# A change to a kernel

A Trainium2 kernel in raw Bass. Each change is traced through the code before it is run; then its result is given, and at the end why.

## The inputs

From the reference program:

~~~python
kernel_name = 'mk_sandwich_d1_jaxref_r8_51b853'
_drawn_inputs = setup_inputs
def setup_inputs(seed: int=0):
    np.random.seed(seed)
    _w = jnp.asarray
    def _L0_attn_setup():
        import jax, jax.numpy as jnp
        import numpy as np
        import math
        D_MODEL = 128
        NUM_HEADS = 16
        D_HEAD = D_MODEL // NUM_HEADS
        BATCH = 4
        SEQ = 256
        def _trunc_normal(key, shape, sd):
            return sd * jax.random.truncated_normal(key, -3.0, 3.0, shape, dtype=jnp.float32)
        key = jax.random.key(seed)
        kx, kq, kk, kv, ko = jax.random.split(key, 5)
        sd = (2.0 / (NUM_HEADS * D_HEAD + D_MODEL)) ** 0.5
        x = jax.random.normal(kx, (BATCH, SEQ, D_MODEL), dtype=jnp.float32)
        WQ = _trunc_normal(kq, (NUM_HEADS, D_HEAD, D_MODEL), sd)
        WK = _trunc_normal(kk, (NUM_HEADS, D_HEAD, D_MODEL), sd)
        WV = _trunc_normal(kv, (NUM_HEADS, D_HEAD, D_MODEL), sd)
        WO = _trunc_normal(ko, (NUM_HEADS, D_MODEL, D_HEAD), sd)
        return {'x': x, 'WQ': WQ, 'WK': WK, 'WV': WV, 'WO': WO}
    _L0_attn_in = _L0_attn_setup()
    def _L0_ffn_setup():
        import jax, jax.numpy as jnp
        import numpy as np
        E, D, F = (8, 128, 512)
        B, S = (4, 256)
        def _layernorm(x, g, b, eps=1e-05):
            mu = jnp.mean(x, axis=-1, keepdims=True)
            var = jnp.var(x, axis=-1, keepdims=True)
            return (x - mu) * jax.lax.rsqrt(var + eps) * g + b
        key = jax.random.key(seed)
        ks = jax.random.split(key, 5)
        return {'input_features': jax.random.normal(ks[0], (B, S, D), jnp.float32), 'centroids': jax.random.normal(ks[1], (E, D), jnp.float32) * 0.1, 'ln_g': jnp.ones((E, D), jnp.float32), 'ln_b': jnp.zeros((E, D), jnp.float32), 'w1': jax.random.normal(ks[2], (E, F, D), jnp.float32) * (1.0 / np.sqrt(D).astype(np.float32)), 'b1': jnp.zeros((E, F), jnp.float32), 'w2': jax.random.normal(ks[3], (E, D, F), jnp.float32) * (1.0 / np.sqrt(F).astype(np.float32)), 'b2': jnp.zeros((E, D), jnp.float32)}
    _L0_ffn_in = _L0_ffn_setup()
    _d = {'L0_attn_x': _L0_attn_in['x'], 'L0_attn_WQ': _L0_attn_in['WQ'], 'L0_attn_WK': _L0_attn_in['WK'], 'L0_attn_WV': _L0_attn_in['WV'], 'L0_attn_WO': _L0_attn_in['WO'], 'L0_ffn_centroids': _L0_ffn_in['centroids'], 'L0_ffn_ln_g': _L0_ffn_in['ln_g'], 'L0_ffn_ln_b': _L0_ffn_in['ln_b'], 'L0_ffn_w1': _L0_ffn_in['w1'], 'L0_ffn_b1': _L0_ffn_in['b1'], 'L0_ffn_w2': _L0_ffn_in['w2'], 'L0_ffn_b2': _L0_ffn_in['b2']}
    _x0 = _d['L0_attn_x']
    _d['L0_attn_x'] = jax.random.normal(jax.random.fold_in(jax.random.key(seed), 1), (16, 256, 128), dtype=_x0.dtype)
    del _x0
    return _d
def setup_inputs(seed=0):
    import zlib
    import numpy as np
    out = dict(_drawn_inputs(seed))
    spreads = {'L0_ffn_ln_g': (1.0, 0.2),
     'L0_ffn_ln_b': (0.0, 0.368),
     'L0_ffn_b1': (0.0, 0.375),
     'L0_ffn_b2': (0.0, 0.271)}
    factors = {}
    for name, (base, spread) in spreads.items():
        noise = np.random.default_rng([zlib.crc32(name.encode()), seed]).standard_normal(out[name].shape)
        drawn = base * np.exp(spread * noise) if base else spread * noise
        out[name] = jnp.asarray(drawn.astype(out[name].dtype))
    for name, factor in factors.items():
        out[name] = (out[name] * factor).astype(out[name].dtype)
    return out
~~~

## The kernel

This version passes the check below. Parts that the changes do not touch are left out, as marked.

~~~python
from contextlib import ExitStack
import numpy as np
import concourse.bass as bass
from concourse import mybir
ALU = mybir.AluOpType
ACT = mybir.ActivationFunctionType
AX_X = mybir.AxisListType.X
F32 = mybir.dt.float32
BF16 = mybir.dt.bfloat16
I32 = mybir.dt.int32
U32 = mybir.dt.uint32
P = 128
EPS = 1e-5
NEG = -1e30
class Nth:
# ... lines 16 to 19 left out
    def times(self, a, b=0):
        return a * self.k + b
    def turns(self, ring, a, b=0):
        return a * (self.k // ring) + b
    def slot(self, ring):
        return self.k % ring
    def follows(self, n):
        return self.k >= n
    def pick(self, table, width=1, step=1, b=0):
        at = self.times(step, b)
        return table[:, at:at + width]
def sandwich_kernel(nc, x, attn_w, w1x, w2t, b2, cent_t, out):
    B, SEQ, D = x.shape
    NH = 16
    DH = D // NH
    E = w1x.shape[0]
    F = w2t.shape[1] // E
    NT = B * SEQ // P
    FC = F // P
    FX = F + 2 + FC
    assert w1x.shape[2] == FX
    NG = NH // 4
    SCALE = float(DH) ** -0.5
    ST = NT + E - 1
    TOK, GATE, EPSV, BIAS, RSTD, GAIN = range(D, D + 6)
    ROW = D + 6
    CAP = (NT + 1) * P
    BASE = P * P
    assert (E - 1) * (NT + 1) + NT - P <= 2 * P
    assert D == P and SEQ == 2 * P and B % 2 == 0
    RING = 3
    UB, XR, OR, WR, ZR = 3, 14, 4, 4, 4
# ... lines 52 to 56 left out
    with ExitStack() as ctx:
        def sb(name, shape, dt=F32):
            return ctx.enter_context(nc.sbuf_tensor(name, shape, dt))
        def ps(name, shape, dt=F32):
            return ctx.enter_context(nc.psum_tensor(name, shape, dt))
        def sem(name):
            return ctx.enter_context(nc.semaphore(name))
        wat = sb("wat", [P, 4, D])
        w1s = sb("w1s", [P, WR, FX])
        w2_tab = sb("w2_tab", [P, E * FC * D])
        b2_tab = sb("b2_tab", [P, E * D])
        cent = sb("cent", [P, E])
        ident = sb("ident", [P, P])
        identb = sb("identb", [P, P], BF16)
        causal = sb("causal", [P, 4, P], BF16)
        before = sb("before", [P, P])
        beforeb = sb("beforeb", [P, P], BF16)
        ones = sb("ones", [P, P])
        onesb = sb("onesb", [P, P], BF16)
        mhalf = sb("mhalf", [P, NT])
        x_all = sb("x_all", [P, NT, D])
        pay = sb("pay", [P, RING, 2, ROW])
# ... lines 79 to 85 left out
        xn = sb("xn", [P, RING, 2, D])
        xnT = sb("xnT", [P, RING, SEQ])
        qkp = sb("qkp", [P, RING, 6, SEQ], BF16)
        res1 = sb("res1", [P, 2, SEQ])
        aug = sb("aug", [P, 2 * RING * NH * SEQ], BF16)
        augv = aug[:, :].rearrange("p (s r h t) -> p s r h t", s=2, r=RING, h=NH)
        qaug, kaug = augv[:, 0], augv[:, 1]
        nmf = sb("nmf", [P, RING, NH, 2])
        nmp = sb("nmp", [P, RING, 2, 2, 16], BF16)
        nmT = sb("nmT", [32, RING, 2, P], BF16)
# ... lines 96 to 103 stand in the diff
        st_ln = sb("st_ln", [P, 2, 2, 6])
# ... lines 105 to 111 left out
        wo = sb("wo", [P, D])
        centc = sb("centc", [P, E])
        fT = sb("fT", [P, 2, P])
        aff = sb("aff", [P, NT, E])
# ... lines 116 to 125 left out
        run = sb("run", [P, NT + 1, E], BF16)
        run0 = sb("run0", [P, E])
        rank = sb("rank", [P, NT, E])
# ... lines 129 to 132 left out
        cnt = sb("cnt", [P, E])
        ends = sb("ends", [P, E], I32)
# ... lines 135 to 142 left out
        def carve(table, *shapes):
            flat = table[:].rearrange("p a b c d -> p (a b c d)" if len(table.shape) == 5 else
                                      "p a b c -> p (a b c)" if len(table.shape) == 4 else "p a b -> p (a b)")
            at, views = 0, []
# ... lines 147 to 157 left out
        nh, nT, hs, zb, zf, zn, zo = carve(vaug, (2, D), (2, P), (2, FC, P), (2, D), (ZR, D), (2, D), (OR, D))
# ... lines 159 to 162 left out
        nbz = sb("nbz", [P, ZR])
# ... lines 164 to 171 stand in the diff
                 "otr_r rden_d on_d onT_r onT_d y_r y_d "
                 "ln_st ln_ag ln_ve ln_rs x2_d fT_r wo_st wo_ag wo_d cm_r cm_d am_d fT_d ar_r ar_d id_in "
                 "ln_sh chosen ex_d al_p al_d run_d pw_d pf_d pos_d total_r tl ends_d rt pads "
                 "nh_d xsT_r nT_d h_r ha_d hd_d z_r zb_d zf_d st_z agg_z ve_z rs_z nb_z zn_d zo_d").split()
# ... lines 176 to 184 left out
        STATS = [(0, 2), (2, 2 * RING), (2 * RING, 4 * RING), (4 * RING, NT // 2 + 2 * RING), (NT // 2 + 2 * RING, NT)]
        block = ctx.enter_context(nc.Block())
# ... lines 187 to 192 stand in the diff
                return S[:, p, c * P:(c + 1) * P]
# ... lines 194 to 203 left out
        def column(t, n):
            return w1s[:, t.slot(WR), F + n:F + n + 1]
        def expert(eng, t):
            return eng.value_load(t.pick(eidx)[0:1], min_val=0, max_val=E - 1)
        def at(i, stage):
            b = i.plus(stage)
            return b if 0 <= b.k <= LAST else None
        def pad(eng, experts):
            for e in experts:
                end = eng.value_load(ends[0:1, e:e + 1], min_val=e * CAP, max_val=(e + 1) * CAP - P)
                eng.dma_start(xs_dram[bass.ds(end, P), :], fill[:, :]).then_inc(s["pads"], 16)
        @block.sync
        def _(sp):
            xv = x.rearrange("b (t p) d -> p (b t) d", p=P)
            sp.dma_start(x_all[:, 0:2, :], xv[:, 0:2, :]).then_inc(s["x_in"], 16)
            sp.dma_start(wat[:, :, :], attn_w.rearrange("k p n -> p k n")).then_inc(s["w_attn"], 16)
            sp.dma_start(x_all[:, 2:2 * RING, :], xv[:, 2:2 * RING, :]).then_inc(s["x_next"], 16)
            sp.dma_start(x_all[:, 2 * RING:NT, :], xv[:, 2 * RING:NT, :]).then_inc(s["x_rest"], 16)
# ... lines 222 to 227 left out
            def parts_in(b):
                p = b.slot(RING)
                sp.wait_ge(qk_w[p], b.turns(RING, 16, 16))
                if b.follows(RING):
                    sp.wait_ge(s["st1_r"], b.times(NG, -NG * (RING - 1)))
# ... lines 233 to 240 left out
            def shift(b, half):
                p = b.slot(RING)
                sp.wait_ge(s["sh_d"], b.times(2, half + 1))
                if b.follows(RING):
                    sp.wait_ge(s["st1_r"], b.times(NG, -NG * (RING - 1)))
                sp.dma_start(qaug[SHIFT:P, p, 8 * half:8 * half + 8].rearrange("c h (q t) -> c (h q) t", t=P),
                             nmT[:, p, half]).then_inc(sh_in[half], 16)
# ... lines 248 to 256 left out
            def step(i):
# ... lines 258 to 269 left out
                if i.k == 0:
                    sp.dma_start(cent[:, :], cent_t).then_inc(s["w_cent"], 16)
# ... lines 272 to 274 left out
            sp.wait_ge(s["ends_d"], 1)
# ... lines 276 to 284 left out
            def rows_in(t):
# ... lines 286 to 290 left out
                sp.dma_start(xs[:, q], xs_dram[bass.ds(row, P), :]).then_inc(xs_in[q], 16)
# ... lines 292 to 309 left out
        def _(pool):
# ... lines 311 to 325 left out
            def low(b):
# ... lines 327 to 330 left out
                g.tensor_tensor(part(p, 2), res1[:, :, :], part(p, 1), op=ALU.subtract).then_inc(s["parts_d"], 1)
            def select(i, gr):
                v = p0[:, gr % 2, :, 0:P]
                pool.wait_ge(s["exp0"], i.times(NG, gr + 1))
                g.affine_select(out=v, in_=v, compare_op=ALU.is_ge, fill=0.0, base=0,
                                pattern=[[0, 4], [1, P]], channel_multiplier=-1).then_inc(s["sel0"], 1)
                pool.wait_ge(s["exp1"], i.times(NG, gr + 1))
# ... lines 338 to 340 left out
            def power(b, n):
                pool.wait_ge(s["ln_ve"], b.times(2, n + 1))
                if n == 0:
                    ins = g.tensor_tensor(rs_y[:, :], ve_y[:, :], mhalf[:, 0:2], op=ALU.pow)
                else:
                    ins = g.tensor_tensor(pay[:, b.slot(RING), :, RSTD:RSTD + 2], ve_x2[:, :, :],
                                          mhalf[:, 0:4].rearrange("p (t n) -> p t n", n=2), op=ALU.pow)
                ins.then_inc(s["ln_rs"], 1)
            def number(b):
                pool.wait_ge(s["x2_d"], b.times(1, 1))
                g.tensor_copy(pay[:, b.slot(RING), :, TOK].bitcast(I32), b.pick(tokid, 2, 2)).then_inc(s["id_in"], 1)
            def scatter(b, t):
# ... lines 353 to 358 left out
                g.indirect_dma_start(out=xs_dram, out_offset=bass.IndirectOffsetOnAxis(ap=pos[:, p, t:t + 1].bitcast(U32), axis=0),
                                     in_=pay[:, p, t, :], in_offset=None).then_inc(scat[p], 16)
# ... lines 361 to 363 left out
            g.memset(ones[:, :], 1.0).then_inc(s["consts"], 1)
            g.tensor_copy(identb[:, :], ident[:, :]).then_inc(s["consts"], 1)
# ... lines 366 to 374 left out
            g.iota(tokid[:, :], [[P, NT]], base=0, channel_multiplier=1).then_inc(s["ids_r"], 1)
# ... lines 376 to 384 left out
            g.iota(fill[:, TOK:TOK + 1].bitcast(I32), [[0, 1]], base=NT * P, channel_multiplier=1).then_inc(s["ids_r"], 1)
# ... lines 386 to 390 left out
            def step(i):
                t, ln, last = at(i, 0), at(i, -2), at(i, -4)
# ... lines 393 to 434 left out
        def _(act):
            a = nc.scalar
            def xnT_out(b):
                p = b.slot(RING)
# ... lines 439 to 451 stand in the diff
                a.activation(part(p, 1), res1[:, :, :], ACT.Copy).then_inc(s["mid_d"], 1)
            def shift_out(b, half):
                act.wait_ge(s["shT_r"], b.times(2, half + 1))
# ... lines 455 to 461 stand in the diff
                if b.follows(RING):
# ... lines 463 to 470 stand in the diff
                    act.wait_ge(s["pv"], i.times(NG, gr - 1))
                a.activation(p0[:, gr % 2], ST0[:, :, :], ACT.Exp, scale=SCALE).then_inc(s["exp0"], 1)
# ... lines 473 to 504 stand in the diff
                a.activation(i.pick(eneg, 2, 2), i.pick(amaxr, 2, 2), ACT.Exp, scale=-1.0).then_inc(s["ex_d"], 1)
            def normalise_x(b):
# ... lines 507 to 509 left out
                for t in (0, 1):
                    src = b.pick(x_all, 1, 2, t).rearrange("p o d -> p (o d)")
# ... lines 512 to 524 left out
            def step(i):
                t, new, nxt, old, l2, ln, last = (at(i, n) for n in (0, 3, 1, -1, -2, -3, -4))
# ... lines 527 to 529 left out
                    y_out(l2)
# ... lines 531 to 540 stand in the diff
                    exp_near(t, 1)
# ... lines 542 to 546 left out
                if ln or last:
                    affinities_and_ranks_out(i.plus(-3), ln, last)
                if t:
                    exp_far(t, 2)
                if nxt:
# ... lines 552 to 559 stand in the diff
                    onT_out(old)
# ... lines 561 to 564 left out
                if ln:
# ... lines 566 to 569 left out
            act.wait_ge(s["ends_d"], 1)
            pad(act, range(1, E, 2))
            def normalise(t):
                q = t.slot(XR)
                act.wait_ge(xs_in[q], t.turns(XR, 16, 16))
                if t.follows(2):
                    act.wait_ge(s["xsT_r"], t.times(1, -1))
                a.activation(nh[:, t.slot(2)], xs[:, q, 0:D], ACT.Identity, scale=xs[:, q, GAIN:GAIN + 1],
                             bias=xs[:, q, BIAS:BIAS + 1]).then_inc(s["nh_d"], 1)
            def apply(t):
# ... lines 580 to 583 left out
                a.activation(zn[:, p], zf[:, z], ACT.Identity, scale=rsz[:, z:z + 1], bias=nbz[:, z:z + 1])\
                    .then_inc(s["zn_d"], 1)
            def enter(t):
                p = t.slot(2)
                act.wait_ge(w1_in[t.slot(WR)], t.turns(WR, 16, 16))
# ... lines 589 to 595 stand in the diff
                act.wait_ge(s["h_r"], t.times(2, 1))
                if t.follows(2):
                    act.wait_ge(s["z_r"], t.times(1, -1))
                for c in range(NA):
                    last = a.activation(hs[:, p, c], hidden(p, c), ACT.Relu, bias=column(t, 2 + c))
# ... lines 601 to 611 left out
            tiles(act, tile_step)
# ... lines 613 to 649 stand in the diff
                if n == 0:
# ... lines 651 to 669 left out
            def scores_near(i, gr):
# ... lines 671 to 673 left out
                if i.k > 0 or gr > 0:
                    pe.wait_ge(s["exp0"], i.times(NG, gr))
# ... lines 676 to 679 left out
            def scores_far(i, gr):
                p = i.slot(RING)
                if i.k > 0 or gr > 0:
                    pe.wait_ge(s["exp1"], i.times(NG, gr))
                for j in range(4):
                    h = 4 * gr + j
# ... lines 686 to 752 stand in the diff
                transpose_x(Nth(n))
# ... lines 754 to 765 left out
            def step(i):
                t, new, nxt, old, l2, ln, last = (at(i, n) for n in (0, 3, 1, -1, -2, -3, -4))
                for gr in range(NG):
# ... lines 769 to 771 left out
                        scores_by_query(nxt, gr, 0)
# ... lines 773 to 779 stand in the diff
                        affinities_and_ranks(i.plus(-3), ln, last)
                    if gr == 3 and old:
                        transpose_on(old)
# ... lines 783 to 788 left out
                    if gr == 0 and old:
                        weigh_values(old, 3)
                    if gr == 0 and ln:
# ... lines 792 to 799 stand in the diff
                        project_qk(new)
# ... lines 801 to 803 left out
                        transpose_x(new)
# ... lines 805 to 812 stand in the diff
            def enter(t):
                p = t.slot(2)
# ... lines 815 to 821 stand in the diff
                pe.wait_ge(s["nT_d"], t.times(1, 1))
                for c in range(FC):
                    if t.follows(2) and c in (0, NA):
                        pe.wait_ge(s["hd_d" if c else "ha_d"], t.times(1, -1))
                    last = mm(hidden(p, c), w1s[:, t.slot(WR), c * P:(c + 1) * P], nT[:, p], start=True, stop=True)
                    if c in (NA - 1, FC - 1):
                        last.then_inc(s["h_r"], 1)
            def down_(t):
# ... lines 830 to 832 left out
                if t.follows(2):
                    pe.wait_ge(s["zb_d"], t.times(1, -1))
# ... lines 835 to 841 stand in the diff
                if n := tile(t, 2):
# ... lines 843 to 848 left out
            tiles(pe, tile_step)
# ... lines 850 to 855 stand in the diff
                    lo, hi = lo + k, min(lo + k + 1, hi)
                for t in range(lo, hi):
                    ins = v.bn_stats(stx[:, t], x_all[:, t])
                    if t == STATS[n][1] - 1:
                        ins.then_inc(s["st_x"], 1)
# ... lines 861 to 872 left out
            def x_bias(n):
                lo, hi = STATS[n]
                dve.wait_ge(s["rs_x"], n + 1)
                v.scalar_tensor_tensor(out=nbx[:, lo:hi], in0=mvx[:, lo:hi, 0], scalar=-1.0, in1=rsx[:, lo:hi],
                                       op0=ALU.mult, op1=ALU.mult).then_inc(s["nb_x"], 1)
            def normalise_x(b):
                p = b.slot(RING)
                for t in (0, 1):
                    src = b.pick(x_all, 1, 2, t).rearrange("p o d -> p (o d)")
                    last = v.tensor_scalar(xn[:, p, t], src, b.pick(mvx, 1, 2, t)[:, :, 0], b.pick(rsx, 1, 2, t),
                                           ALU.subtract, ALU.mult)
                last.then_inc(s["xn_r"], 1)
            def residue(b):
# ... lines 886 to 892 stand in the diff
                n = 3 * gr + u
# ... lines 894 to 904 left out
            def shift_parts(b, half):
                p = b.slot(RING)
                src = nmf[:, p, 8 * half:8 * half + 8].rearrange("p h q -> p (h q)")
                dve.wait_ge(s["red"], b.times(12, 6 * half + 6))
                if b.follows(RING):
                    dve.wait_ge(s["shT_r"], b.times(2, half + 1 - 2 * RING))
# ... lines 911 to 925 stand in the diff
                if n == 1:
                    dve.wait_ge(s["wo_st"], 1)
                    v.bn_aggr(mv_wo[:, :], st_wo[:, :]).then_inc(s["wo_ag"], 1)
                if n == 2:
                    dve.wait_ge(s["wo_ag"], 1)
# ... lines 931 to 937 stand in the diff
                    return lambda t: yb[:, b.slot(RING), t]
                return lambda t: pay[:, b.slot(RING), t, 0:D]
            def moments(b, n):
                return mv_x2[:, b.slot(2)] if n else mv_y[:, :]
            def ln_stats(b, n):
                dve.wait_ge(s[("y_d", "x2_d")[n]], b.times(1, 1))
# ... lines 944 to 973 left out
            def choose(b, n):
                if n == 0:
                    dve.wait_ge(s["ar_d"], b.times(1, 1))
                    v.tensor_reduce(b.pick(amax, 2, 2), b.pick(aff, 2, 2), op=ALU.max, axis=AX_X).then_inc(s["chosen"], 1)
# ... lines 978 to 998 left out
            def scale_max(b):
                dve.wait_ge(s["chosen"], b.times(4, 1))
                dve.wait_ge(s["ln_rs"], b.times(2, 2))
                v.tensor_tensor(b.pick(amaxr, 2, 2), b.pick(amax, 2, 2), pay[:, b.slot(RING), :, RSTD],
                                ALU.mult).then_inc(s["am_d"], 1)
            def alphas(b, n):
# ... lines 1005 to 1009 left out
                else:
                    dve.wait_ge(s["al_p"], b.times(1, 1))
                    v.reciprocal(pay[:, b.slot(RING), :, GATE], b.pick(eneg, 2, 2)).then_inc(s["al_d"], 1)
            def ln_shift(b):
                row = pay[:, b.slot(RING)]
                dve.wait_ge(s["ln_rs"], b.times(2, 2))
                v.scalar_tensor_tensor(out=row[:, :, BIAS], in0=moments(b, 1)[:, :, 0], scalar=-1.0, in1=row[:, :, GAIN],
                                       op0=ALU.mult, op1=ALU.mult).then_inc(s["ln_sh"], 1)
            def place(b, n):
                if n == 0:
                    dve.wait_ge(s["ar_d"], b.times(1, 2))
                    v.tensor_tensor(b.pick(posw, 2, 2), b.pick(rank, 2, 2), b.pick(hot, 2, 2),
                                    ALU.mult).then_inc(s["pw_d"], 1)
                if n == 1:
                    dve.wait_ge(s["pw_d"], b.times(1, 1))
                    v.tensor_reduce(b.pick(posf, 2, 2), b.pick(posw, 2, 2), op=ALU.add, axis=AX_X).then_inc(s["pf_d"], 1)
                if n == 2:
                    dve.wait_ge(s["pf_d"], b.times(1, 1))
                    v.tensor_scalar(pos[:, b.slot(RING)], b.pick(posf, 2, 2), float(BASE), None, ALU.add).then_inc(s["pos_d"], 1)
            dve.wait_ge(s["rs_x"], 1)
            normalise_x(Nth(0))
            dve.wait_ge(s["x_next"], 16)
            x_stats(1)
# ... lines 1033 to 1039 stand in the diff
            v.memset(qaug[:, 1].bitcast(F32), 0.0).then_inc(s["qzero"], 1)
            v.memset(qaug[:, 2].bitcast(F32), 0.0).then_inc(s["qzero"], 1)
# ... lines 1042 to 1044 left out
            x_stats(2)
            x_variance(2)
# ... lines 1047 to 1054 stand in the diff
                if gr % 2:
                    shift_parts(Nth(0), gr // 2)
# ... lines 1057 to 1059 left out
            def step(i):
                new, nxt, old = at(i, 3), at(i, 1), at(i, -1)
# ... lines 1062 to 1071 left out
                    x_bias(i.k + 2)
                if l2:
# ... lines 1074 to 1081 stand in the diff
                    ln_variance(l2, 0)
# ... lines 1083 to 1089 stand in the diff
                    maxima_and_stats(i, nxt, 1, 2)
                if nxt:
# ... lines 1092 to 1143 left out
            def link(ins):
                chain[0] += 1
# ... lines 1146 to 1153 stand in the diff
            cur, n = 0, 1
            while n < E:
                v.tensor_copy(ntile[:, cur + 1, 0:n], ntile[:, cur, 0:n])
                link(v.tensor_tensor(ntile[:, cur + 1, n:E], ntile[:, cur, n:E], ntile[:, cur, 0:E - n], ALU.add))
# ... lines 1158 to 1167 left out
            v.tensor_scalar(rows_at[:, :], rowf[:, 1], float(E * CAP), None, ALU.min).then_inc(s["rt"], 1)
# ... lines 1169 to 1171 left out
            def relu(t):
# ... lines 1173 to 1177 left out
                for c in range(NA, FC):
                    last = v.tensor_scalar(hs[:, p, c], hidden(p, c), column(t, 2 + c), 0.0, ALU.add, ALU.max)
                last.then_inc(s["hd_d"], 1)
            def add_bias(t):
# ... lines 1182 to 1188 stand in the diff
                if t.follows(ZR):
                    dve.wait_ge(s["zn_d"], t.times(1, 1 - ZR))
                v.scalar_tensor_tensor(out=zf[:, z], in0=zb[:, p], scalar=xs[:, q, GATE:GATE + 1], in1=xs[:, q, 0:D],
                                       op0=ALU.mult, op1=ALU.add).then_inc(s["zf_d"], 1)
# ... lines 1193 to 1203 left out
            def z_bias(t):
                z = t.slot(ZR)
                dve.wait_ge(s["rs_z"], t.times(1, 1))
                v.scalar_tensor_tensor(out=nbz[:, z:z + 1], in0=mvz[:, z, 0:1], scalar=-1.0, in1=rsz[:, z:z + 1],
                                       op0=ALU.mult, op1=ALU.mult).then_inc(s["nb_z"], 1)
            def add_x(t):
# ... lines 1210 to 1213 left out
                v.tensor_tensor(zo[:, t.slot(OR)], zn[:, p], xs[:, q, 0:D], ALU.add).then_inc(s["zo_d"], 1)
# ... lines 1215 to 1233 left out
def kernel(L0_attn_x, L0_attn_WQ, L0_attn_WK, L0_attn_WV, L0_attn_WO, L0_ffn_centroids, L0_ffn_ln_g, L0_ffn_ln_b,
# ... lines 1235 to 1237 left out
    nh, dh, d = L0_attn_WQ.shape
# ... lines 1239 to 1245 stand in the diff
                          np.asarray(L0_ffn_b1).reshape(e, f // 128, 128).transpose(0, 2, 1)], axis=2)
    arrays = {"x": L0_attn_x, "attn_w": attn_w, "w1x": w1x, "w2t": w2t,
              "b2": L0_ffn_b2, "cent_t": np.asarray(L0_ffn_centroids).T}
    nc = bacc.Bacc("TRN2", target_bir_lowering=False, num_devices=1)
    ins, args = {}, {}
    for name, value in arrays.items():
        value = np.ascontiguousarray(value)
        ins[f"in_{name}"] = value
        args[name] = nc.dram_tensor(f"in_{name}", value.shape, mybir.dt.from_np(value.dtype), kind="ExternalInput").ap()
# ... lines 1255 to 1257 left out
~~~

## The check

Each version is built for the chip and then run in the instruction-level simulator with its race detector on. The run must end, and the outputs must be finite and agree with the reference within bounds. A version can fail by a data race, a semaphore race, a deadlock, NaN or inf, wrong values, a read of memory that it has not written, or a refusal by the build. The simulator fills memory that was never written with NaN and refuses most reads of bytes that still belong to an earlier tile.

## Change 1, to the kernel above

~~~diff
--- before.py
+++ after.py
@@ -96,8 +96,8 @@
         vaug = sb("vaug", [P, RING, 2, NH, 32])
         p0 = sb("p0", [P, 2, 4, SEQ])
         p1 = sb("p1", [P, 2, 4, P])
-        oT = sb("oT", [P, 4, SEQ])
-        rden = sb("rden", [P, 2, NH])
+        oT = sb("oT", [P, 2, SEQ])
+        rden = sb("rden", [P, 2 * NH])
         on = sb("on", [P, 2, NH, DH])
         onT = sb("onT", [P, SEQ])
         yb = sb("yb", [P, RING, 2, D])
@@ -164,8 +164,9 @@
         S = ps("S", [P, 2, 512])
         ST0 = ps("ST0", [P, 4, SEQ])
         ST1 = ps("ST1", [P, 4, P])
-        O = ps("O", [P, 2, 2, SEQ])
-        M = ps("M", [P, 512])
+        O = ps("O", [P, 2, SEQ])
+        MA = ps("MA", [P, 512])
+        MB = ps("MB", [P, 512])
         names = ("w_attn w_cent w_ffn x_in x_next x_rest qzero kone ids_r consts pmem vmem vones "
                  "st_x agg_x ve_x rs_x nb_x xn_r xnT_r xnT_d qk_r hi_d r1_d mid_d parts_d "
                  "v_r v_d s_r red nm_hi nm_d shT_r sh_d st0_r st1_r exp0 exp1 sel0 sel1 pv o_ev "
@@ -187,6 +188,8 @@
         LAST = B - 1
         def part(p, c):
             return qkp[:, p, c:6 - c:5 - 2 * c, :]
+        def vgroups(p):
+            return vaug[:, p].rearrange("p t (a o j) n -> p (t a) o j n", o=2, j=4)
         NA = FC // 2
         def hidden(p, c):
             if c < NA:
@@ -439,13 +442,13 @@
                 act.wait_ge(s["xnT_r"], b.times(1, 1))
                 if b.follows(RING):
                     act.wait_ge(s["v_r"], b.times(1, 1 - RING))
-                a.activation(xnT[:, p], M[:, 0:SEQ], ACT.Copy).then_inc(s["xnT_d"], 1)
+                a.activation(xnT[:, p], MA[:, 0:SEQ], ACT.Copy).then_inc(s["xnT_d"], 1)
             def high(b):
                 p = b.slot(RING)
                 act.wait_ge(s["qk_r"], b.times(1, 1))
                 if b.follows(RING):
                     act.wait_ge(qk_w[p], b.turns(RING, 16))
-                a.activation(part(p, 0), M[:, :].rearrange("p (s t) -> p s t", s=2), ACT.Copy).then_inc(s["hi_d"], 1)
+                a.activation(part(p, 0), MB[:, :].rearrange("p (s t) -> p s t", s=2), ACT.Copy).then_inc(s["hi_d"], 1)
             def middle(b):
                 p = b.slot(RING)
                 act.wait_ge(s["r1_d"], b.times(1, 1))
@@ -455,7 +458,7 @@
                 if b.follows(RING):
                     act.wait_ge(sh_in[half], b.times(16, 16 * (1 - RING)))
                 p = b.slot(RING)
-                a.activation(nmT[:, p, half], M[:, 0:P // 2].bitcast(BF16)[0:32, 0:P], ACT.Copy).then_inc(s["sh_d"], 1)
+                a.activation(nmT[:, p, half], (MA, MB)[half][:, 0:P // 2].bitcast(BF16)[0:32, 0:P], ACT.Copy).then_inc(s["sh_d"], 1)
             def v_out(b):
                 p = b.slot(RING)
                 act.wait_ge(s["v_r"], b.times(1, 1))
@@ -463,8 +466,10 @@
                     act.wait_ge(s["pv"], b.times(NG, NG * (1 - RING)))
                 else:
                     act.wait_ge(s["vones"], p + 1)
-                a.activation(vaug[:, p, :, :, 0:DH], M[:, 0:SEQ].rearrange("p (t h d) -> p t h d", t=2, d=DH),
-                             ACT.Copy).then_inc(s["v_d"], 1)
+                src = MB[:, 0:SEQ].rearrange("p (g o j d) -> p g o j d", o=2, j=4, d=DH)
+                for odd in (0, 1):
+                    last = a.activation(vgroups(p)[:, :, odd, :, 16 * odd:16 * odd + DH], src[:, :, odd], ACT.Copy)
+                last.then_inc(s["v_d"], 1)
             def exp_near(i, gr):
                 act.wait_ge(s["st0_r"], i.times(NG, gr + 1))
                 if i.k > 0 or gr >= 2:
@@ -473,32 +478,32 @@
             def exp_far(i, gr):
                 act.wait_ge(s["st1_r"], i.times(NG, gr + 1))
                 a.activation(p1[:, gr % 2], ST1[:, :, :], ACT.Exp, scale=SCALE).then_inc(s["exp1"], 1)
-            def o_out(i, half):
-                act.wait_ge(s["pv"], i.times(NG, 2 * half + 2))
+            def o_out(i):
+                act.wait_ge(s["pv"], i.times(NG, NG))
                 if i.follows(1):
-                    act.wait_ge(s["otr_r"], i.times(2))
-                a.activation(oT[:, 2 * half:2 * half + 2], O[:, half], ACT.Copy).then_inc(s["o_ev"], 1)
+                    act.wait_ge(s["otr_r"], i.times(1))
+                a.activation(oT[:, :, :], O[:, :, :], ACT.Copy).then_inc(s["o_ev"], 1)
             def onT_out(i):
                 act.wait_ge(s["onT_r"], i.times(1, 1))
                 if i.follows(1):
                     act.wait_ge(s["y_r"], i.times(1))
-                a.activation(onT[:, :], M[:, 0:SEQ], ACT.Copy).then_inc(s["onT_d"], 1)
+                a.activation(onT[:, :], MA[:, 0:SEQ], ACT.Copy).then_inc(s["onT_d"], 1)
             def y_out(i):
                 act.wait_ge(s["y_r"], i.times(1, 1))
                 if i.follows(RING):
                     act.wait_ge(s["x2_d"], i.times(1, 1 - RING))
-                a.activation(yb[:, i.slot(RING)], M[:, 0:SEQ].rearrange("p (t d) -> p t d", t=2), ACT.Copy).then_inc(s["y_d"], 1)
+                a.activation(yb[:, i.slot(RING)], MA[:, 0:SEQ].rearrange("p (t d) -> p t d", t=2), ACT.Copy).then_inc(s["y_d"], 1)
             def fT_out(i):
                 act.wait_ge(s["fT_r"], i.times(1, 1))
                 if i.follows(1):
                     act.wait_ge(s["ar_r"], i.times(1))
-                a.activation(fT[:, :, :], M[:, 0:SEQ].rearrange("p (t n) -> p t n", t=2), ACT.Copy).then_inc(s["fT_d"], 1)
+                a.activation(fT[:, :, :], MA[:, 0:SEQ].rearrange("p (t n) -> p t n", t=2), ACT.Copy).then_inc(s["fT_d"], 1)
             def affinities_and_ranks_out(n, ln, last):
                 act.wait_ge(s["ar_r"], n.times(1, 1))
                 if ln:
-                    ins = a.activation(ln.pick(aff, 2, 2), M[:, 0:2 * E].rearrange("p (t e) -> p t e", e=E), ACT.Copy)
+                    ins = a.activation(ln.pick(aff, 2, 2), MB[:, 0:2 * E].rearrange("p (t e) -> p t e", e=E), ACT.Copy)
                 if last:
-                    ins = a.activation(last.pick(rank, 2, 2), M[:, 2 * E:4 * E].rearrange("p (t e) -> p t e", e=E), ACT.Copy)
+                    ins = a.activation(last.pick(rank, 2, 2), MB[:, 2 * E:4 * E].rearrange("p (t e) -> p t e", e=E), ACT.Copy)
                 ins.then_inc(s["ar_d"], 1)
             def exp_negative(i):
                 act.wait_ge(s["am_d"], i.times(1, 1))
@@ -531,10 +536,10 @@
                 if t:
                     exp_far(t, 0)
                     shift_out(t, 1)
+                if old:
+                    o_out(old)
                 if new:
                     normalise_x(new)
-                if old:
-                    o_out(old, 1)
                 if ln:
                     fT_out(ln)
                 if t:
@@ -552,8 +557,6 @@
                     shift_out(nxt, 0)
                 if nxt:
                     v_out(nxt)
-                if t:
-                    o_out(t, 0)
                 if t:
                     exp_near(t, 3)
                 if old:
@@ -589,7 +592,7 @@
                 act.wait_ge(s["xsT_r"], t.times(1, 1))
                 if t.follows(2):
                     act.wait_ge(s["h_r"], t.times(2, -2))
-                a.activation(nT[:, p], (M, ST1[:, 0])[p][:, 0:P], ACT.Identity, scale=column(t, 0),
+                a.activation(nT[:, p], (MA, ST1[:, 0])[p][:, 0:P], ACT.Identity, scale=column(t, 0),
                              bias=column(t, 1)).then_inc(s["nT_d"], 1)
             def relu(t):
                 p = t.slot(2)
@@ -613,37 +616,37 @@
         @block.tensor
         def _(pe):
             mm = nc.tensor.matmul
-            m_free = [[]]
-            def take_m():
-                for name, value in m_free[0]:
+            m_free = [[], []]
+            def take_m(k):
+                for name, value in m_free[k]:
                     pe.wait_ge(s[name], value)
             def transpose_x(b):
-                take_m()
+                take_m(0)
                 pe.wait_ge(s["xn_r"], b.times(1, 1))
                 for t in (0, 1):
-                    last = nc.tensor.transpose(M[:, t * P:(t + 1) * P], xn[:, b.slot(RING), t], ident[:, :])
+                    last = nc.tensor.transpose(MA[:, t * P:(t + 1) * P], xn[:, b.slot(RING), t], ident[:, :])
                 last.then_inc(s["xnT_r"], 1)
                 m_free[0] = [("xnT_d", b.times(1, 1))]
             def project_qk(b):
-                take_m()
+                take_m(1)
                 pe.wait_ge(s["xnT_d"], b.times(1, 1))
                 for w in (0, 1):
-                    last = mm(M[:, w * SEQ:(w + 1) * SEQ], wat[:, w], xnT[:, b.slot(RING)], start=True, stop=True)
+                    last = mm(MB[:, w * SEQ:(w + 1) * SEQ], wat[:, w], xnT[:, b.slot(RING)], start=True, stop=True)
                 last.then_inc(s["qk_r"], 1)
-                m_free[0] = [("hi_d", b.times(1, 1)), ("r1_d", b.times(1, 1))]
+                m_free[1] = [("hi_d", b.times(1, 1)), ("r1_d", b.times(1, 1))]
             def project_v(b):
-                take_m()
+                take_m(1)
                 for t in (0, 1):
-                    last = mm(M[:, t * P:(t + 1) * P], xnT[:, b.slot(RING), t * P:(t + 1) * P], wat[:, 2],
+                    last = mm(MB[:, t * P:(t + 1) * P], xnT[:, b.slot(RING), t * P:(t + 1) * P], wat[:, 2],
                               start=True, stop=True)
                 last.then_inc(s["v_r"], 1)
-                m_free[0] = [("v_d", b.times(1, 1))]
+                m_free[1] = [("v_d", b.times(1, 1))]
             def transpose_shift(b, half):
-                take_m()
+                take_m(half)
                 pe.wait_ge(s["nm_d"], b.times(2, half + 1))
-                nc.tensor.transpose(M[:, 0:P // 2].bitcast(BF16)[0:32, 0:P],
+                nc.tensor.transpose((MA, MB)[half][:, 0:P // 2].bitcast(BF16)[0:32, 0:P],
                                     nmp[:, b.slot(RING), half].rearrange("p c r -> p (c r)"), identb[:, :]).then_inc(s["shT_r"], 1)
-                m_free[0] = [("sh_d", b.times(2, half + 1))]
+                m_free[half] = [("sh_d", b.times(2, half + 1))]
             def scores_by_query(b, gr, u):
                 p = b.slot(RING)
                 n = 3 * gr + u
@@ -686,67 +689,69 @@
                     last = mm(ST1[:, j], kaug[:, p, h, P:SEQ], qaug[:, p, h, P:SEQ], start=True, stop=True)
                 last.then_inc(s["st1_r"], 1)
             def weigh_values(i, gr):
-                p = i.slot(RING)
+                p, odd = i.slot(RING), gr % 2
                 if gr == 0:
                     pe.wait_ge(s["v_d"], i.times(1, 1))
-                if i.k > 0 and gr % 2 == 0:
-                    pe.wait_ge(s["o_ev"], i.times(2, gr // 2 - 1))
+                if i.k > 0 and gr == 0:
+                    pe.wait_ge(s["o_ev"], i.times(1))
                 pe.wait_ge(s["sel0"], i.times(NG, gr + 1))
                 for j in range(4):
-                    mm(O[32 * j:32 * j + 32, gr // 2, gr % 2, :], vaug[:, p, 0, 4 * gr + j], p0[:, gr % 2, j],
-                       start=True, stop=False)
+                    mm(O[32 * j:32 * j + 32, gr // 2, :], vaug[:, p, 0, 4 * gr + j], p0[:, odd, j],
+                       start=not odd, stop=False)
                 pe.wait_ge(s["sel1"], i.times(NG, gr + 1))
                 for j in range(4):
-                    last = mm(O[32 * j:32 * j + 32, gr // 2, gr % 2, P:SEQ], vaug[:, p, 1, 4 * gr + j], p1[:, gr % 2, j],
-                              start=False, stop=True)
+                    last = mm(O[32 * j:32 * j + 32, gr // 2, P:SEQ], vaug[:, p, 1, 4 * gr + j], p1[:, odd, j],
+                              start=False, stop=bool(odd))
                 last.then_inc(s["pv"], 1)
-            def transpose_o(i, qb):
-                take_m()
-                pe.wait_ge(s["o_ev"], i.times(2, 2))
-                for gr in range(NG):
-                    last = nc.tensor.transpose(M[:, gr * P:(gr + 1) * P], oT[:, gr, qb * P:(qb + 1) * P], ident[:, :])
+            def transpose_o(i):
+                take_m(1)
+                pe.wait_ge(s["o_ev"], i.times(1, 1))
+                for qb in (0, 1):
+                    for half in (0, 1):
+                        at = 2 * qb + half
+                        last = nc.tensor.transpose(MB[:, at * P:(at + 1) * P], oT[:, half, qb * P:(qb + 1) * P], ident[:, :])
                 last.then_inc(s["otr_r"], 1)
-                m_free[0] = [("on_d", i.times(2, qb + 1))]
+                m_free[1] = [("on_d", i.times(1, 1))]
             def transpose_on(i):
-                take_m()
-                pe.wait_ge(s["on_d"], i.times(2, 2))
+                take_m(0)
+                pe.wait_ge(s["on_d"], i.times(1, 1))
                 for qb in (0, 1):
-                    last = nc.tensor.transpose(M[:, qb * P:(qb + 1) * P], on[:, qb].rearrange("p h v -> p (h v)"), ident[:, :])
+                    last = nc.tensor.transpose(MA[:, qb * P:(qb + 1) * P], on[:, qb].rearrange("p h v -> p (h v)"), ident[:, :])
                 last.then_inc(s["onT_r"], 1)
                 m_free[0] = [("onT_d", i.times(1, 1))]
             def project_o(i):
-                take_m()
+                take_m(0)
                 if i.k == 0:
                     pe.wait_ge(s["wo_d"], 1)
                 for qb in (0, 1):
-                    last = mm(M[:, qb * P:(qb + 1) * P], onT[:, qb * P:(qb + 1) * P], wo[:, :], start=True, stop=True)
+                    last = mm(MA[:, qb * P:(qb + 1) * P], onT[:, qb * P:(qb + 1) * P], wo[:, :], start=True, stop=True)
                 last.then_inc(s["y_r"], 1)
                 m_free[0] = [("y_d", i.times(1, 1))]
             def transpose_f(i):
-                take_m()
+                take_m(0)
                 pe.wait_ge(s["x2_d"], i.times(1, 1))
                 for t in (0, 1):
-                    last = nc.tensor.transpose(M[:, t * P:(t + 1) * P], pay[:, i.slot(RING), t, 0:D], ident[:, :])
+                    last = nc.tensor.transpose(MA[:, t * P:(t + 1) * P], pay[:, i.slot(RING), t, 0:D], ident[:, :])
                 last.then_inc(s["fT_r"], 1)
                 m_free[0] = [("fT_d", i.times(1, 1))]
             def centroid_sums():
-                take_m()
+                take_m(1)
                 pe.wait_ge(s["w_cent"], 16)
-                mm(M[:, 0:E], ones[:, :], cent[:, :], start=True, stop=True).then_inc(s["cm_r"], 1)
-                m_free[0] = [("cm_d", 1)]
+                mm(MB[:, 0:E], ones[:, :], cent[:, :], start=True, stop=True).then_inc(s["cm_r"], 1)
+                m_free[1] = [("cm_d", 1)]
             def affinities_and_ranks(n, ln, last):
-                take_m()
+                take_m(1)
                 if ln:
                     pe.wait_ge(s["fT_d"], ln.times(1, 1))
                     for t in (0, 1):
-                        ins = mm(M[:, t * E:(t + 1) * E], fT[:, t], centc[:, :], start=True, stop=True)
+                        ins = mm(MB[:, t * E:(t + 1) * E], fT[:, t], centc[:, :], start=True, stop=True)
                 if last:
                     pe.wait_ge(s["run_d"], last.times(2, 2))
-                    rank_m = M[:, 2 * E:4 * E].rearrange("p (t e) -> p t e", e=E)
+                    rank_m = MB[:, 2 * E:4 * E].rearrange("p (t e) -> p t e", e=E)
                     mm(rank_m, beforeb[:, :], last.pick(hot, 2, 2), start=True, stop=False)
                     ins = mm(rank_m, onesb[:, :], last.pick(run, 2, 2), start=False, stop=True)
                 ins.then_inc(s["ar_r"], 1)
-                m_free[0] = [("ar_d", n.times(1, 1))]
+                m_free[1] = [("ar_d", n.times(1, 1))]
             pe.wait_ge(s["consts"], 2)
             pe.wait_ge(s["w_attn"], 16)
             for n in (0, 1):
@@ -773,7 +778,7 @@
                     if gr == 0 and l2:
                         project_o(l2)
                     if gr == 1 and old:
-                        transpose_o(old, 0)
+                        transpose_o(old)
                     if gr == 2 and i.k == 1:
                         centroid_sums()
                     if gr == 2 and (ln or last):
@@ -792,8 +797,6 @@
                         transpose_f(ln)
                     if gr > 0 and t:
                         weigh_values(t, gr - 1)
-                    if gr == 1 and old:
-                        transpose_o(old, 1)
                     if gr == 2 and nxt:
                         transpose_shift(nxt, 0)
                     if gr == 3 and new:
@@ -805,8 +808,8 @@
                     if gr == 2 and nxt:
                         project_v(nxt)
             iterations(pe, step)
-            take_m()
-            mm(M[:, 0:E], onesb[:, :], run[:, NT], start=True, stop=True).then_inc(s["total_r"], 1)
+            take_m(0)
+            mm(MA[:, 0:E], onesb[:, :], run[:, NT], start=True, stop=True).then_inc(s["total_r"], 1)
             pe.wait_ge(s["rt"], 1)
             pe.wait_ge(s["w_ffn"], 16 * (E + 1))
             kept = {}
@@ -815,7 +818,7 @@
                 pe.wait_ge(s["nh_d"], t.times(1, 1))
                 if t.follows(2):
                     pe.wait_ge(s["nT_d"], t.times(1, -1))
-                nc.tensor.transpose((M, ST1[:, 0])[p][:, 0:P], nh[:, p], ident[:, :]).then_inc(s["xsT_r"], 1)
+                nc.tensor.transpose((MA, ST1[:, 0])[p][:, 0:P], nh[:, p], ident[:, :]).then_inc(s["xsT_r"], 1)
             def up(t):
                 p = t.slot(2)
                 pe.wait_ge(w1_in[t.slot(WR)], t.turns(WR, 16, 16))
@@ -835,7 +838,7 @@
                 for c in range(FC):
                     if c == NA:
                         pe.wait_ge(s["hd_d"], t.times(1, 1))
-                    last = mm(O[:, p, 0, 0:D], hs[:, p, c], w2_tab[:, bass.ds(e * (FC * D) + c * D, D)],
+                    last = mm((O[:, 0], MB)[p][:, 0:D], hs[:, p, c], w2_tab[:, bass.ds(e * (FC * D) + c * D, D)],
                               start=(c == 0), stop=(c == FC - 1))
                 last.then_inc(s["z_r"], 1)
             def tile_step(t):
@@ -850,6 +853,9 @@
         @block.vector
         def _(dve):
             v = nc.vector
+            def ones_of_values(p):
+                v.memset(vgroups(p)[:, :, 0, :, DH:DH + 1], 1.0)
+                v.memset(vgroups(p)[:, :, 1, :, 16 + DH:17 + DH], 1.0).then_inc(s["vones"], 1)
             def x_stats(n, k=None):
                 lo, hi = STATS[n]
                 if k is not None:
@@ -886,7 +892,7 @@
                 dve.wait_ge(s["hi_d"], b.times(1, 1))
                 if b.follows(1):
                     dve.wait_ge(s["parts_d"], b.times(1))
-                v.tensor_tensor(res1[:, :, :], M[:, :].rearrange("p (s t) -> p s t", s=2), part(b.slot(RING), 0),
+                v.tensor_tensor(res1[:, :, :], MB[:, :].rearrange("p (s t) -> p s t", s=2), part(b.slot(RING), 0),
                                 ALU.subtract).then_inc(s["r1_d"], 1)
             def maxima(b, gr, u):
                 p = b.slot(RING)
@@ -911,15 +917,15 @@
                 v.tensor_copy(nmp[:, p, half, 0], src).then_inc(s["nm_hi"], 1)
                 dve.wait_ge(s["nm_hi"], b.times(2, half + 1))
                 v.tensor_tensor(nmp[:, p, half, 1], src, nmp[:, p, half, 0], ALU.subtract).then_inc(s["nm_d"], 1)
-            def divide(i, qb):
-                mo = M[:, :].rearrange("p (h n) -> p h n", n=32)
-                dve.wait_ge(s["otr_r"], i.times(2, qb + 1))
-                v.reciprocal(rden[:, qb], mo[:, :, DH]).then_inc(s["rden_d"], 1)
-                dve.wait_ge(s["rden_d"], i.times(2, qb + 1))
+            def divide(i):
+                mo = MB[:, :].rearrange("p (h n) -> p h n", n=16)
+                dve.wait_ge(s["otr_r"], i.times(1, 1))
+                v.reciprocal(rden[:, :], mo[:, :, DH]).then_inc(s["rden_d"], 1)
+                dve.wait_ge(s["rden_d"], i.times(1, 1))
                 if i.follows(1):
                     dve.wait_ge(s["onT_r"], i.times(1))
-                v.tensor_tensor(on[:, qb], mo[:, :, 0:DH], rden[:, qb].unsqueeze(2).to_broadcast([P, NH, DH]),
-                                ALU.mult).then_inc(s["on_d"], 1)
+                v.tensor_tensor(on[:, :, :, :].rearrange("p b h d -> p (b h) d"), mo[:, :, 0:DH],
+                                rden[:, :].unsqueeze(2).to_broadcast([P, 2 * NH, DH]), ALU.mult).then_inc(s["on_d"], 1)
             def centre_wo(n):
                 if n == 0:
                     v.bn_stats(st_wo[:, :], wat[:, 3]).then_inc(s["wo_st"], 1)
@@ -931,7 +937,7 @@
                     v.tensor_scalar(wo[:, :], wat[:, 3], mv_wo[:, 0:1], None, ALU.subtract).then_inc(s["wo_d"], 1)
             def centre_centroids():
                 dve.wait_ge(s["cm_r"], 1)
-                v.scalar_tensor_tensor(out=centc[:, :], in0=M[:, 0:E], scalar=-1.0 / D, in1=cent[:, :],
+                v.scalar_tensor_tensor(out=centc[:, :], in0=MB[:, 0:E], scalar=-1.0 / D, in1=cent[:, :],
                                        op0=ALU.mult, op1=ALU.add).then_inc(s["cm_d"], 1)
             def ln_src(b, n):
                 if n == 0:
@@ -1033,7 +1039,7 @@
             x_variance(1)
             v.memset(vaug[:, 0], 0.0).then_inc(s["vmem"], 1)
             dve.wait_ge(s["vmem"], 1)
-            v.memset(vaug[:, 0, :, :, DH:DH + 1], 1.0).then_inc(s["vones"], 1)
+            ones_of_values(0)
             dve.wait_ge(s["rs_x"], 2)
             normalise_x(Nth(1))
             residue(Nth(0))
@@ -1047,8 +1053,8 @@
             v.memset(vaug[:, 1], 0.0)
             v.memset(vaug[:, 2], 0.0).then_inc(s["vmem"], 1)
             dve.wait_ge(s["vmem"], 2)
-            v.memset(vaug[:, 1, :, :, DH:DH + 1], 1.0).then_inc(s["vones"], 1)
-            v.memset(vaug[:, 2, :, :, DH:DH + 1], 1.0).then_inc(s["vones"], 1)
+            ones_of_values(1)
+            ones_of_values(2)
             for gr in range(NG):
                 for u in range(3):
                     maxima(Nth(0), gr, u)
@@ -1074,8 +1080,6 @@
                     ln_aggregate(l2, 0)
                 if nxt:
                     maxima_and_stats(i, nxt, 1, 0)
-                if old:
-                    divide(old, 0)
                 if nxt:
                     maxima_and_stats(i, nxt, 1, 1)
                 if l2:
@@ -1083,7 +1087,7 @@
                 if l4:
                     alphas(l4, 0)
                 if old:
-                    divide(old, 1)
+                    divide(old)
                 if l4:
                     alphas(l4, 1)
                 if nxt:
@@ -1146,8 +1150,8 @@
                 ins.then_inc(s["tl"], 1)
                 dve.wait_ge(s["tl"], chain[0])
             dve.wait_ge(s["total_r"], 1)
-            v.tensor_scalar(ends[:, :], M[:, 0:E], float(BASE), None, ALU.add).then_inc(s["ends_d"], 1)
-            link(v.tensor_tensor(cnt[:, :], M[:, 0:E], starts[:, :], ALU.subtract))
+            v.tensor_scalar(ends[:, :], MA[:, 0:E], float(BASE), None, ALU.add).then_inc(s["ends_d"], 1)
+            link(v.tensor_tensor(cnt[:, :], MA[:, 0:E], starts[:, :], ALU.subtract))
             link(v.tensor_tensor(above[:, :, :], cnt[:, :].unsqueeze(2).to_broadcast([P, E, NT]),
                                  steps[:, :].unsqueeze(1).to_broadcast([P, E, NT]), ALU.is_gt))
             link(v.tensor_reduce(ntile[:, 0], above[:, :, :], op=ALU.add, axis=AX_X))
@@ -1182,7 +1186,7 @@
                 p = t.slot(2)
                 e = kept.pop(t.k)
                 dve.wait_ge(s["z_r"], t.times(1, 1))
-                v.tensor_tensor(zb[:, p], O[:, p, 0, 0:D], b2_tab[:, bass.ds(e * D, D)], ALU.add).then_inc(s["zb_d"], 1)
+                v.tensor_tensor(zb[:, p], (O[:, 0], MB)[p][:, 0:D], b2_tab[:, bass.ds(e * D, D)], ALU.add).then_inc(s["zb_d"], 1)
             def residual(t):
                 p, z, q = t.slot(2), t.slot(ZR), t.slot(XR)
                 dve.wait_ge(s["zb_d"], t.times(1, 1))
@@ -1239,7 +1243,8 @@
     e, f, _ = L0_ffn_w1.shape
     attn_w = np.stack([np.asarray(w).transpose(2, 1, 0).reshape(d, nh * dh) for w in (L0_attn_WQ, L0_attn_WK)]
                       + [np.asarray(L0_attn_WV).reshape(nh * dh, d).T]
-                      + [np.asarray(L0_attn_WO).transpose(0, 2, 1).reshape(nh * dh, d)])
+                      + [np.asarray(L0_attn_WO).transpose(0, 2, 1).reshape(2, 2, 4, dh, d).transpose(0, 2, 1, 3, 4)
+                         .reshape(nh * dh, d)])
     w2t = np.asarray(L0_ffn_w2).reshape(e, d, f // 128, 128).transpose(3, 0, 2, 1).reshape(128, -1)
     w1x = np.concatenate([np.asarray(L0_ffn_w1).transpose(0, 2, 1), np.asarray(L0_ffn_ln_g)[:, :, None],
                           np.asarray(L0_ffn_ln_b)[:, :, None],
~~~

### Trace

1. Hunks in order.
- `oT` goes from 4 to 2 planes. `rden` becomes `[P, 2 * NH]`.
- PSUM: `O` becomes `[P, 2, SEQ]`, and `M` becomes `MA` and `MB`.
- `vgroups(p)` is a new view of `vaug`.
- ACT: `xnT_out`, `onT_out`, `y_out`, `fT_out` read `MA`. `high`, `v_out`, `affinities_and_ranks_out` read `MB`. `shift_out` reads by half. `v_out` becomes two writes. `o_out` runs once per batch and moves before `normalise_x(new)`.
- PE: `m_free` has one list per bank. `weigh_values` accumulates gr pairs. `transpose_o` runs once. The total goes to `MA`, and `down_` to `O[:, 0]` or `MB`.
- DVE: `ones_of_values`, single `divide`, `residue` and `centre_centroids` on `MB`, `ends`/`cnt` on `MA`, `add_bias` on `O[:, 0]` or `MB`.
- Host: rows of the WO matrix are permuted.

2. PSUM space. `S` is 4 KiB (2 banks), `ST0` 4 KiB (2), `ST1` 2 KiB (1), `O` 2·256·4 = 2 KiB (1), `MA` 1, `MB` 1: eight in all. SBUF shrinks.

3. Do two accumulation groups collide in `O`? It is now a single bank. For gr=0, `start=not odd` is True on columns 0:256 of quadrant j. `vaug[:, p, 1]` then adds on P:SEQ. For gr=1, start is False on all 256 columns, so it adds where gr=0 set the bits. Each j has its own quadrant, so j=1's start leaves j=0's bits alone. For gr=2, start clears the bits of the whole bank, half 0 included; the Trainium skill's PSUM page says bits are cleared and data kept. Half 0 has had its last write by then, since gr=1 is issued earlier and matmuls complete in order. No start falls between gr=2 and gr=3. The sums are intact.

4. Do the added rows contaminate each other? An even gr fills value columns 0:8 and a one at `DH:DH + 1` = 8. An odd gr fills 16:24 and a one at `16 + DH:17 + DH` = 24. Everything else is zero from the `vaug` memsets. A head of an even gr therefore adds zeros to rows 16..31, and one of an odd gr to rows 0..15. `select` masks `p0` before the matmul, and the zeros meet finite numbers.

5. Views. `vaug[:, p]` is `[P,2,16,32]`, with t stride 512. Splitting 16 into a=2, o=2, j=4 gives a stride of 256, so (t a) merges evenly to 4. The slice is `[P,4,4,8]`. The source `MB[:, 0:SEQ]` holds t·128 + h·8 + d; with g=4, o=2, j=4, d=8 it is the same (t a), o, j order and also `[P,4,4,8]`. Both have three free dimensions. The write goes to SBUF and only the read is PSUM, which ACT may do.

6. Is `vones` still right? `v_out` waits `p + 1`. Each `ones_of_values` increments once, on the second memset. The Vector queue is strict FIFO, so the first memset precedes it. Three calls in slot order give 1, 2, 3. Each stands behind a `vmem` wait of 1 or 2, which covers the zero fill.

7. Head order. `oT` row is 32j + 16·odd + d, plane half. `at = 2 * qb + half` puts it at MB column 128·at + 32j + 16·odd + d. `mo` with n=16 gives index 16·qb + 8·half + 2j + odd, from 0 to 31. `on` flattened as (b h) has h' = 8·half + 2j + odd. The true head is 4·gr + j with gr = 2·half + odd. The host reshapes to (half, odd, j, dh, d) and transposes (0,2,1,3,4), giving (half, j, odd). The rows match `onT`. `centre_wo` averages within a row and so does not care about row order.

8. `O` and `oT` reuse. For batch 0 `o_out` waits pv ≥ 4; for batch i, 4(i+1). PE's gr=0 write for i waits o_ev ≥ i, meaning batches 0..i-1 are evacuated. `o_out(i)` waits otr_r ≥ i, which is `transpose_o(i-1)` finished. At i=1: pv 8, o_ev 1, otr_r 1. At 15: pv 64, 15, 15. ACT never reads the `O` bank beside a PE write.

9. Does splitting `M` lose an ordering that the single list gave?
- `project_qk` keeps `xnT_d`. `project_v(b)` comes after `project_qk(b)`, so `xnT` is ready.
- `project_o` reads `onT` with no wait of its own. `transpose_on` at gr=3 leaves `("onT_d", i+1)` in `m_free[0]`. The printed order shows `project_qk` (bank 1) after it, then `project_o(l2)` at the next gr=0. Its `take_m(0)` waits it; were a `transpose_x` between them, that call would have waited it.
- `affinities_and_ranks` reads `centc`. `centroid_sums` leaves `cm_d`, consumed by `project_v(nxt)` in the same i=1 step, well before i=3.
- `fT_d`, `x2_d`, `on_d` and `nm_d` are waited explicitly.

10. Readers of each bank. `residue` (DVE) and `high` (ACT) both read `MB`; the former waits `hi_d`, and `m_free[1]` lists `hi_d` and `r1_d`. `divide` reads `MB` twice, and `on_d` rides the second instruction of an in-order queue. The first read precedes it, and `rden_d` guards the same-engine read of `rden`. `rden` for the next batch is overwritten only after otr_r ≥ i+1, itself behind on_d ≥ i.

11. Deadlock with `o_out(old)` moved. It needs `weigh_values(old, 3)` at PE gr=0. Before that PE does `project_o(l2)`, score work and presumably the second shift, whose exact place is left out; `y_out`, `exp_far(t, 0)` and `shift_out(t, 1)` all precede `o_out` on ACT. `transpose_f` and `transpose_x` come after `weigh_values` in the loop body. Selecting (old, 3) needs exponentials of the previous ACT step; Pool's step order is left out. `transpose_o(old)` at gr=1 needs o_ev, already passed before `exp_near(t, 1)`. The later `MB` user at gr=2 needs `on_d`, and `divide(old)` stands after maxima of gr=1, which PE issues without needing `MB`. No cycle appears.

12. Tail. The total uses `take_m(0)`; `run[:, NT]` is covered by run_d at `last`. May `down_(1)` overwrite `MB` before ACT's final rank copy? PE waits rt ≥ 1. `place(15, 0)` on DVE waits ar_d ≥ 17, the final count, and its Vector work precedes `rt` in the phase order; the exact call line is left out. `MA`'s total readers precede `rt` too. `O[:, 0]` was evacuated before PE's `transpose_o(15)`. `down_` alternates two banks behind `zb_d` ≥ t-1, as `add_bias` reads the same tuple. The `vaug` carve sums to 256+256+1024+256+512+256+512 = 3072 floats, exactly `vaug`. Whether a left-out carve uses `oT` or `rden` cannot be seen.

13. Weighing. No fault is met in the printed lines. The riskiest new access is the odd group's accumulation onto a shared `O` bank, closed by `start=not odd` with zero columns in `vgroups`. Next is `project_o` reading `onT`, closed by `take_m(0)`. The forecast is a pass, with residual doubt in the left-out step lines and carves.

Verdict before the run: it passes the check (chance of passing: 88 in 100).

### Result

The version passed the check. It also gave the right result on a Trainium2 chip.

## Why change 1 passed

A near version failed with a data race:

~~~text
PsumBankConflict: PSUM bank conflict (core 0): PE WRITE(O) and the earlier Activation READ(O) both use PSUM bank 5, partitions 0-31, and nothing orders them: the earlier instruction is Activation instruction #26 and engine PE is only synchronized with Activation instructions through #22.
Prior Instruction I-2549 : ACT Activation wait:S[pv]>=2 out=[dt.float32@oT_set:[[512, 128], [1, 256]]] in=[dt.float32@O_set:[[512, 128], [1, 256]], 0, 1, 0] func=ActivationFunctionType.Copy  update:S[o_ev]++1
[cut]
~~~

From that version to this one:

~~~diff
--- before.py
+++ after.py
@@ -479,9 +479,9 @@
                 act.wait_ge(s["st1_r"], i.times(NG, gr + 1))
                 a.activation(p1[:, gr % 2], ST1[:, :, :], ACT.Exp, scale=SCALE).then_inc(s["exp1"], 1)
-            def o_out(i, half):
-                act.wait_ge(s["pv"], i.times(NG, 2 * half + 2))
+            def o_out(i):
+                act.wait_ge(s["pv"], i.times(NG, NG))
                 if i.follows(1):
                     act.wait_ge(s["otr_r"], i.times(1))
-                a.activation(oT[:, half], O[:, half], ACT.Copy).then_inc(s["o_ev"], 1)
+                a.activation(oT[:, :, :], O[:, :, :], ACT.Copy).then_inc(s["o_ev"], 1)
             def onT_out(i):
                 act.wait_ge(s["onT_r"], i.times(1, 1))
@@ -537,8 +537,8 @@
                     exp_far(t, 0)
                     shift_out(t, 1)
+                if old:
+                    o_out(old)
                 if new:
                     normalise_x(new)
-                if old:
-                    o_out(old, 1)
                 if ln:
                     fT_out(ln)
@@ -558,6 +558,4 @@
                 if nxt:
                     v_out(nxt)
-                if t:
-                    o_out(t, 0)
                 if t:
                     exp_near(t, 3)
@@ -695,6 +693,6 @@
                 if gr == 0:
                     pe.wait_ge(s["v_d"], i.times(1, 1))
-                if i.k > 0 and not odd:
-                    pe.wait_ge(s["o_ev"], i.times(2, gr // 2 - 1))
+                if i.k > 0 and gr == 0:
+                    pe.wait_ge(s["o_ev"], i.times(1))
                 pe.wait_ge(s["sel0"], i.times(NG, gr + 1))
                 for j in range(4):
@@ -708,5 +706,5 @@
             def transpose_o(i):
                 take_m(1)
-                pe.wait_ge(s["o_ev"], i.times(2, 2))
+                pe.wait_ge(s["o_ev"], i.times(1, 1))
                 for qb in (0, 1):
                     for half in (0, 1):
~~~

`O` is now `[P, 2, SEQ]`: 2·256·4 = 2 KiB, one bank. The easiest break was ACT evacuating one half while PE writes the other.

The near version did that. Its `o_out` waited `2 * half + 2`, so half 0 of batch 0 was read at `S[pv]>=2`, the wait in the message. PE's wait was `i.times(2, gr // 2 - 1)` under `i.k > 0 and not odd`. Batch 0 had none, and at gr=2 of a later batch it asked for only 2i, which excludes that batch's half 0. The unnamed PE write is likely `weigh_values` of batch 0 at gr=2.

The message states the rule: nothing orders two engines on bank 5, partitions 0-31. The PSUM page of the Trainium skill agrees: guard by bank × quadrant, not address. In the original kernel the halves lay in different banks of `O[P, 2, 2, SEQ]`.

Here `act.wait_ge(s["pv"], i.times(NG, NG))` holds the one read until all four groups are written, and `pe.wait_ge(s["o_ev"], i.times(1))` holds the next batch's gr=0 until the read ends. `start=not odd` keeps each pair of groups summing, and a gr=2 start clears bits, not half 0's data.

The trace in hindsight. The forecast was right. Step 8 decided it: pv ≥ 4(i+1) for the read and o_ev ≥ i for the next write, which recount correctly; step 3 closed the bit clearing.

Step 11 is false where it says "`divide(old)` stands after maxima of gr=1": it stands after `maxima_and_stats(i, nxt, 1, 1)` and before `maxima_and_stats(i, nxt, 1, 2)`, so after two of the three. The ordering conclusion is unharmed.

Step 11 rested on Pool's step order and the place of the second shift, step 12 on the call line of `place` and on unseen carves. The pass settles that none of these fails in the simulator; the chip run gave the right result.

To carry over. When a PSUM tensor is shrunk so that parts once in separate banks share one, check that each evacuation waits for every earlier write to that bank × quadrant and that the next write there waits for the evacuation, even where the columns are disjoint.
